# A change to a kernel

A Trainium2 kernel in raw Bass. Each change is traced through the code before it is run; then its result is given, and at the end why.

## The inputs

From the reference program:

~~~python
kernel_name = 'mk_conv_seq_d1_conv_nchw256_a8ae09'
_drawn_inputs = setup_inputs
def setup_inputs(seed: int = 0):
    np.random.seed(seed)
    _w = jnp.asarray
    def _rec_inputs():
        import jax
        import jax.numpy as jnp
        _gk = jax.random.key(seed)
        x = -0.000125 + 0.9999 * jax.random.normal(jax.random.fold_in(_gk, 1), (8, 256, 128, 128), jnp.float32)
        return x
    x = _rec_inputs()
    def _L0_conv_setup():
        import jax, jax.numpy as jnp
        import numpy as np
        M = 7
        EPS = 1e-08
        def _aniso_kernels(params):
            theta = jnp.arctan2(params[:, 0], params[:, 1]) / 2.0 + jnp.pi / 2.0
            lam1 = jnp.exp(params[:, 2])
            lam2 = 1.0 / (lam1 + EPS)
            lin = jnp.linspace(-(M // 2), M // 2, M, dtype=params.dtype)
            yy, xx = jnp.meshgrid(lin, lin, indexing='ij')
            cos_t = jnp.cos(theta)[:, None, None]
            sin_t = jnp.sin(theta)[:, None, None]
            x_rot = xx * cos_t + yy * sin_t
            y_rot = -xx * sin_t + yy * cos_t
            k = jnp.exp(-(x_rot ** 2 / (2.0 * lam1[:, None, None] ** 2) + y_rot ** 2 / (2.0 * lam2[:, None, None] ** 2)))
            return k / (k.sum(axis=(1, 2), keepdims=True) + EPS)
        key = jax.random.key(seed)
        ks = jax.random.split(key, 6)
        B, C, H, W = (8, 256, 128, 128)
        return {'x': jax.random.normal(ks[0], (B, C, H, W), dtype=jnp.float32), 'w1': jax.random.normal(ks[1], (M * M, 32), dtype=jnp.float32) * 0.1, 'b1': jnp.zeros((32,), dtype=jnp.float32), 'w2': jax.random.normal(ks[2], (32, 3), dtype=jnp.float32) * 0.1, 'b2': jnp.zeros((3,), dtype=jnp.float32), 'wr': jax.random.normal(ks[3], (256, 256), dtype=jnp.float32) * (1.0 / 16.0)}
    _L0_conv_all = _L0_conv_setup()
    _L0_conv_in = {k: v for k, v in _L0_conv_all.items() if k in ('w1', 'b1', 'w2', 'b2', 'wr', )}
    del _L0_conv_all
    return {
        "x": x,
        "L0_conv_w1": _L0_conv_in["w1"],
        "L0_conv_b1": _L0_conv_in["b1"],
        "L0_conv_w2": _L0_conv_in["w2"],
        "L0_conv_b2": _L0_conv_in["b2"],
        "L0_conv_wr": _L0_conv_in["wr"],
    }
def setup_inputs(seed=0):
    import zlib
    import numpy as np
    out = dict(_drawn_inputs(seed))
    spreads = {'L0_conv_b1': (0.0, 0.324), 'L0_conv_b2': (0.0, 0.1)}
    factors = {'L0_conv_w1': 4.141}
    for name, (base, spread) in spreads.items():
        noise = np.random.default_rng([zlib.crc32(name.encode()), seed]).standard_normal(out[name].shape)
        drawn = base * np.exp(spread * noise) if base else spread * noise
        out[name] = jnp.asarray(drawn.astype(out[name].dtype))
    for name, factor in factors.items():
        out[name] = (out[name] * factor).astype(out[name].dtype)
    return out
~~~

## The kernel

This version passes the check below. Parts that the changes do not touch are left out, as marked.

~~~python
from contextlib import ExitStack
import numpy as np
import concourse.bass as bass
from concourse import mybir
F32 = mybir.dt.float32
BF16 = mybir.dt.bfloat16
ALU = mybir.AluOpType
ACT = mybir.ActivationFunctionType
AX = mybir.AxisListType
P = 128
NB, C, H, W = 8, 256, 128, 128
KS = 7
R = 3
EPS = 1e-8
TH = 2.0 * np.pi / 128
CH = C // P
NR = 7
GROUPS = 16
TILES = 32
ROWS = H // TILES
XS = 4
OS = 3
QC = 16
HC = QC // 2
CHUNKS = C // QC
EARLY_FRONT = 4
EARLY_ROWS = 10
REPS = 6
KROWS = REPS * 2 * NR
PARTS = [(0, 0), (0, 1), (0, 2), (1, 0), (1, 1), (2, 0)]
CENTRE_PAIRS = 25
TERMS = [(0, 1, 0, 1, 1), (0, -1, 1, 1, 2), (0, 1, 0, 2, 3), (0, -1, 1, 2, 4), (0, 1, 0, 3, 5), (0, -1, 1, 3, 6),
# ... lines 33 to 37 left out
SCALES = [-1, 1, -2, 2]
def term_rounds():
    rounds, left = [], list(TERMS)
    while left:
        seen, now = set(), []
        for t in list(left):
            if t[0] not in seen:
                seen.add(t[0])
                now.append(t)
                left.remove(t)
        rounds.append(now)
    return rounds
ROUNDS = term_rounds()
def waves(sign):
    n = np.arange(P)
    s = np.where(n % 2 == 1, float(sign), 1.0)
    cols = [s]
    for q in range(1, R + 1):
        cols += [s * np.cos(TH * q * n), s * np.sin(TH * q * n)]
    return np.stack(cols, 1)
def wrapped():
    v = np.zeros((KS, NR, NR), complex)
    def wave(q, s):
        u = np.zeros(NR, complex)
        if q == 0:
            u[0] = 1
        else:
            u[2 * abs(q) - 1] = 1
            u[2 * abs(q)] = s * 1j * np.sign(q)
        return u
# ... lines 68 to 73 left out
CORNER_PAIRS = [(a, b) for a in range(R + 1, KS) for b in range(KS) if b != R]
def bf16_bits(a):
    bits = a.astype(np.float32).view(np.uint32).astype(np.uint64)
    return ((bits + 0x7FFF + ((bits >> 16) & 1)) >> 16).astype(np.uint16)
def bf16_parts(a):
    parts, rest = [], a.astype(np.float64)
    for _ in range(3):
        p = (bf16_bits(rest).astype(np.uint32) << 16).view(np.float32).astype(np.float64)
        parts.append(p)
        rest = rest - p
    return parts
def tables():
    low, nyq = waves(1), waves(-1)
    m, d = np.arange(P), np.arange(-R, R + 1)
    proj_n = np.zeros((P, 32))
    proj_n[:, 0:NR], proj_n[:, NR:2 * NR] = low, nyq
    proj_m = np.zeros((P, 32))
    proj_m[:, 0:NR] = nyq
    trig = np.stack([np.cos(TH * np.outer(d, m)), np.sin(TH * np.outer(d, m))], 1)
    xx, yy = np.zeros((P, 63)), np.zeros((P, 63))
    f = np.arange(49)
    xx[:, :49], yy[:, :49] = f % KS - R, f // KS - R
    xx[:KS, 49:56], yy[:KS, 49:56] = d[None, :], d[:, None]
    xx[:KS, 56:63], yy[:KS, 56:63] = d[:, None], d[None, :]
    v = wrapped()
    corner = np.zeros((49, len(CORNER_PAIRS), 49))
    for i, (a, b) in enumerate(CORNER_PAIRS):
        for aa, bb in ((a, b), (KS - 1 - a, KS - 1 - b)):
            t = np.einsum("rp,sq->pqrs", v[aa], v[bb]).real
            corner[:, i, :] += t.reshape(49, 49)
    e = [p.T for p in bf16_parts(nyq)]
    waves_n = np.zeros((REPS, 2, NR, P))
    waves_m = np.zeros((REPS, 2, NR, P))
    for i, (_, part) in enumerate(PARTS):
        waves_n[i, 0] = e[part]
        waves_m[i, 1] = e[part]
    waves_n, waves_m = waves_n.reshape(KROWS, P), waves_m.reshape(KROWS, P)
    f32 = lambda a: np.ascontiguousarray(a.astype(np.float32))
    bf = lambda a: np.ascontiguousarray(bf16_bits(a))
    return {
        "proj_n": f32(proj_n), "proj_m": f32(proj_m), "nyq_t": f32(nyq.T), "trig": f32(trig),
        "grid": f32(np.stack([xx, yy], 1)), "corner": f32(corner), "ident": f32(np.eye(P)),
        "ident_bf": bf(np.eye(P)), "waves_n": bf(waves_n), "waves_m": bf(waves_m),
    }
def build(nc, x, w1a, w1b, b1, w2, b2, wrt, tab, out):
    with ExitStack() as ctx:
        def sb(name, shape, dt=F32):
            return ctx.enter_context(nc.sbuf_tensor(name, shape, dt))
        def sem(name):
            return ctx.enter_context(nc.semaphore(name))
        zt = sb("zt", [P, H, C])
        xin = sb("xin", [P, XS, 1024])
        shared = sb("shared", [P, OS * 1024])
        xo = shared[:, :].rearrange("p (s f) -> p s f", s=OS)
        parts = [shared[:, i * 672:(i + 1) * 672].bitcast(BF16).rearrange("p (o k r) -> p o k r", o=QC, k=REPS)
                 for i in range(2)]
        spread = shared[0:KROWS, 1344:2368].bitcast(BF16).rearrange("p (o f) -> p o f", o=QC)
        rest = shared[:, 2368:2816].rearrange("p (s o r) -> p s o r", s=2, o=QC)
        beta = sb("beta", [P, 2 * NR, C])
        gd = sb("gd", [P, 2 * NR, C])
        dproj = sb("dproj", [P, NR, C])
        raw = sb("raw", [P, 2, 512])
        proj_n = sb("proj_n_sb", [P, 32])
        proj_m = sb("proj_m_sb", [P, 32])
        nyq_t = sb("nyq_t_sb", [NR, P])
        trig = sb("trig_sb", [KS, 2, P])
        grid = sb("grid_sb", [P, 2, 63])
        corner = sb("corner_sb", [49, len(CORNER_PAIRS), 49])
# ... lines 142 to 155 left out
        wt = sb("wt", [P, H])
# ... lines 157 to 159 left out
        taken = [0]
        def scratch(rows, n):
            taken[0] += n
            assert taken[0] <= NR * C
            return flat[0:rows, taken[0] - n:taken[0]]
# ... lines 165 to 175 left out
        ps = ctx.enter_context(nc.psum_tensor("ps", [P, 8, 512], F32))
        turned_parts = [ps[0:KROWS, 4 + i, :].bitcast(BF16).rearrange("p (o f) -> p o f", o=QC // 2) for i in range(2)]
        const_in = sem("const_in")
        const_set = sem("const_set")
        xin_in = [sem(f"xin_in{i}") for i in range(XS)]
        xres_in = [sem(f"xres_in{i}") for i in range(OS)]
        stored = [sem(f"stored{i}") for i in range(OS)]
        raw_mm, raw_sb, trn_mm, trn_sb = sem("raw_mm"), sem("raw_sb"), sem("trn_mm"), sem("trn_sb")
        z_mm, z_sb = sem("z_mm"), sem("z_sb")
        turn_mm, out_add = sem("turn_mm"), sem("out_add")
        wz_done = sem("wz_done")
        delta_done = sem("delta_done")
        gamma_done = sem("gamma_done")
        lead_set, rest_set, mid_set, low_set = sem("lead_set"), sem("rest_set"), sem("mid_set"), sem("low_set")
        split_mm, split_sb = sem("split_mm"), sem("split_sb")
# ... lines 191 to 200 left out
        kap_mm, kap_sb, init_mm, init_sb = sem("kap_mm"), sem("kap_sb"), sem("init_mm"), sem("init_sb")
        dve_step = sem("dve_step")
        shared_free = sem("shared_free")
        turn_read = sem("turn_read")
        dproj_free = sem("dproj_free")
        passed = sem("passed")
        consts = [(proj_n, tab["proj_n"]), (proj_m, tab["proj_m"]), (nyq_t, tab["nyq_t"]), (trig, tab["trig"]),
                  (grid, tab["grid"]), (corner, tab["corner"]), (ident, tab["ident"]),
                  (ident_bf, tab["ident_bf"].bitcast(BF16)), (waves_n, tab["waves_n"].bitcast(BF16)),
                  (waves_m, tab["waves_m"].bitcast(BF16)), (wrt_sb, wrt),
                  (w1a_sb, w1a), (w1b_sb, w1b), (b1_sb, b1), (w2_sb, w2), (b2_sb, b2)]
        CONST_READY = 16 * len(consts)
        TURNS = 2 * TILES
        slot_tiles = [len(range(s, TILES, OS)) for s in range(OS)]
        ring_tiles = 2 * TILES // XS
        def front_base(k):
            return k * (2 * GROUPS)
        block_ctx = ctx.enter_context(nc.Block())
        def own_wait(engine):
            engine.sem_inc(passed, 1)
        @block_ctx.sync
        def _(sp):
            for dst, src in consts:
                sp.dma_start(dst[:], src).then_inc(const_in, 16)
            def front_load(k, first):
                for u in range(TILES):
                    if u >= XS:
                        sp.wait_ge(raw_mm, front_base(k) + (u - XS) // 2 + 1)
                    elif not first:
                        sp.wait_ge(z_mm, k * TURNS - 2 * (XS - u) + 2)
                    sp.dma_start(xin[:, u % XS, :].rearrange("p (c m) -> p c m", c=8),
                                 x[k, 8 * u:8 * u + 8, :, :].rearrange("c n m -> n c m")).then_inc(xin_in[u % XS], 16)
            def mix_load(k):
                for t in range(TILES):
                    if t >= XS:
                        sp.wait_ge(z_mm, k * TURNS + 2 * (t - XS) + 2)
                    else:
                        sp.wait_ge(raw_mm, front_base(k) + (TILES + t - XS) // 2 + 1)
                    sp.dma_start(xin[:, t % XS, :].rearrange("p (h f) -> p h f", h=CH),
                                 x[k, :, ROWS * t:ROWS * (t + 1), :].rearrange("(h c) n m -> c h (n m)", h=CH))\
                      .then_inc(xin_in[t % XS], 16)
            front_load(0, True)
            mix_load(0)
            with sp.Fori(0, NB - 1) as k:
                front_load(k + 1, False)
                mix_load(k + 1)
        @block_ctx.gpsimd
        def _(pool):
            def store(k, t):
                pool.wait_ge(out_add, k * TURNS + 2 * t + 2)
                own_wait(pool)
                pool.dma_start(out[k, :, ROWS * t:ROWS * (t + 1), :].rearrange("(h c) n m -> c h (n m)", h=CH),
                               xo[:, t % OS, :].rearrange("p (h f) -> p h f", h=CH)).then_inc(stored[t % OS], 16)
            def turn_io(k):
                pool.wait_ge(corr_mm, (k + 1) * 2 * CHUNKS)
                for t in range(TILES):
                    if t >= OS:
                        pool.wait_ge(stored[t % OS], 16 * (k * slot_tiles[t % OS] + t // OS))
                    own_wait(pool)
                    pool.dma_start(xo[:, t % OS, :].rearrange("p (h f) -> p h f", h=CH),
                                   x[k, :, ROWS * t:ROWS * (t + 1), :].rearrange("(h c) n m -> c h (n m)", h=CH))\
                        .then_inc(xres_in[t % OS], 16)
                    if t >= 1:
                        store(k, t - 1)
                store(k, TILES - 1)
                for s in range(OS):
                    pool.wait_ge(stored[s], 16 * (k + 1) * slot_tiles[s])
                pool.sem_inc(shared_free, 1)
            pool.sem_inc(shared_free, 1)
            with pool.Fori(0, NB - 1) as k:
                turn_io(k)
            turn_io(NB - 1)
            for s in range(OS):
                pool.wait_ge(stored[s], 16 * NB * slot_tiles[s])
        @block_ctx.tensor
        def _(pe):
            mm = nc.tensor.matmul
            tr = nc.tensor.transpose
            def front_project(k, g):
                if g >= 1:
                    pe.wait_ge(raw_sb, front_base(k) + g)
                for j in range(4):
                    u = 2 * g + j // 2
                    if j % 2 == 0:
                        pe.wait_ge(xin_in[u % XS], 16 * (k * ring_tiles + u // XS + 1))
                    last = mm(ps[32 * j:32 * j + 32, 6, :], proj_n[:],
                              xin[:, u % XS, 512 * (j % 2):512 * (j % 2) + 512], start=True, stop=True)
                last.then_inc(raw_mm, 1)
            def front_turn(k, g):
                pe.wait_ge(raw_sb, front_base(k) + g + 1)
                if g >= 1:
                    pe.wait_ge(trn_sb, front_base(k) + g)
                for i in range(4):
                    last = tr(ps[:, 7, P * i:P * (i + 1)], raw[:, g % 2, P * i:P * (i + 1)], ident[:])
                last.then_inc(trn_mm, 1)
            def project_m(k):
                base = front_base(k) + GROUPS
                def turn(g):
                    pe.wait_ge(raw_sb, base + g + 1)
                    if g >= 2:
                        pe.wait_ge(trn_sb, base + g - 1)
                    for i in range(4):
                        last = tr(ps[:, g % 2, P * i:P * (i + 1)], raw[:, g % 2, i:512:4], ident[:])
                    last.then_inc(trn_mm, 1)
                pe.wait_ge(z_sb, (k + 1) * TURNS)
                pe.wait_ge(init_sb, (k + 1) * 4)
                for g in range(GROUPS):
                    if g >= 2:
                        pe.wait_ge(raw_sb, base + g - 1)
                    for j in range(4):
                        o = 16 * g + 4 * j
                        last = mm(ps[32 * j:32 * j + 32, 4 + g % 2, :], proj_m[:], zt[:, :, o:o + 4],
                                  start=True, stop=True)
                    last.then_inc(raw_mm, 1)
                    if g >= 1:
                        turn(g - 1)
                turn(GROUPS - 1)
            def corr(k, front_too):
                def split_turn(q, half):
                    if half == 0:
                        pe.wait_ge(low_set, k * CHUNKS + q + 1)
                    if q >= 1:
                        pe.wait_ge(split_sb, k * 2 * CHUNKS + 2 * q - 1 + half)
                    for o in range(HC):
                        last = tr(turned_parts[half][:, o, :],
                                  parts[q % 2][:, HC * half + o, :, :].rearrange("p k r -> p (k r)"), ident_bf[:])
                    last.then_inc(split_mm, 1)
                def add_up(q, half):
                    if q >= 1:
                        pe.wait_ge(corr_add, k * 2 * CHUNKS + 2 * q - 1 + half)
                    pe.wait_ge(split_sb, k * 2 * CHUNKS + 2 * q + half + 1)
                    for o in range(HC * half, HC * (half + 1)):
                        if o % 4 == 0:
                            mm(ps[:, o // 4, :], waves_m[:], spread[:, o:o + 4, :].rearrange("p o f -> p (o f)"),
                               start=True, stop=True)
                        last = mm(ps[:, o // 4, P * (o % 4):P * (o % 4 + 1)], spread[:, o, :], waves_n[:],
                                  start=False, stop=True, skip_group_check=True)
                    last.then_inc(corr_mm, 1)
                pe.wait_ge(trn_sb, front_base(k) + 2 * GROUPS)
                pe.wait_ge(turn_read, k + 1)
                for q in range(-1, CHUNKS):
                    g = EARLY_FRONT + q + 1
                    for half in range(2):
                        if q + 1 < CHUNKS:
                            split_turn(q + 1, half)
                        if q >= 0:
                            add_up(q, half)
                        if front_too and g < GROUPS:
                            (front_project, front_turn)[half](k + 1, g)
            def turn(k, t):
                for h in range(CH):
                    if t == 0:
                        if h == 0:
                            pe.wait_ge(corr_add, (k + 1) * 2 * CHUNKS)
                    else:
                        pe.wait_ge(out_add, k * TURNS + 2 * t - 1 + h)
                    for i in range(ROWS):
                        last = tr(ps[:, 2 + h, P * i:P * (i + 1)], zt[:, ROWS * t + i, P * h:P * (h + 1)], ident[:])
                    last.then_inc(turn_mm, 1)
            def mix(k, t):
                u = TILES + t
                pe.wait_ge(xin_in[u % XS], 16 * (k * ring_tiles + u // XS + 1))
                for pair in range(2):
                    if t >= 1:
                        pe.wait_ge(z_sb, k * TURNS + 2 * t - 1 + pair)
                    for i in range(2):
                        for h in range(CH):
                            row = 512 * h + P * (2 * pair + i)
                            last = mm(ps[:, pair, C * i:C * (i + 1)], xin[:, u % XS, row:row + P],
                                      wrt_sb[:, h, :], start=(h == 0), stop=(h == CH - 1))
                    last.then_inc(z_mm, 1)
            def small(k, t):
                if t == 0:
                    pe.wait_ge(trn_sb, front_base(k) + GROUPS)
                    for h in range(CH):
                        for r in range(NR):
                            last = mm(ps[:, 5, 49 * h + NR * r:49 * h + NR * (r + 1)], beta[:, r, P * h:P * (h + 1)],
                                      proj_n[:, 0:NR], start=True, stop=True)
                    last.then_inc(stat_mm, 1)
                if t < NR:
                    if t >= 1:
# ... lines 382 to 400 left out
                if t == 4:
# ... lines 402 to 404 left out
                    mm(ps[0:32, 5, 104:105], w1b_sb[:], cen[0:CENTRE_PAIRS - 1, :],
                       start=False, stop=True).then_inc(hid_mm, 1)
                if t == 5:
                    pe.wait_ge(hid_set, k + 1)
                    mm(ps[:, 5, 108:111], hid_rep, w2_sb[:], start=True, stop=False)
                    mm(ps[:, 5, 108:111], ones[0:1, :], b2_sb[:], start=False, stop=True).then_inc(par_mm, 1)
                if t == 9:
                    pe.wait_ge(kern_set, k + 1)
# ... lines 413 to 423 left out
                if t == 11:
                    pe.wait_ge(bmix_sb, (k + 1) * NR)
                    for h in range(CH):
                        for r in range(NR):
                            last = mm(ps[:, 7, 49 * h + NR * r:49 * h + NR * (r + 1)], gd[:, NR + r, P * h:P * (h + 1)],
                                      proj_m[:, 0:NR], start=True, stop=True)
                    last.then_inc(eps_mm, 1)
                if t == 12:
                    pe.wait_ge(eps_set, k + 1)
# ... lines 433 to 436 left out
                if 16 <= t < 20:
# ... lines 438 to 450 left out
                    if i >= 1:
                        pe.wait_ge(init_sb, 4 * k + i)
                    mm(ps[:, 7, 0:C * len(rows)], nyq_t[:], raw[0:NR, i % 2, 0:C * len(rows)],
                       start=True, stop=True).then_inc(init_mm, 1)
            pe.wait_ge(const_in, CONST_READY)
            pe.wait_ge(const_set, 2)
            for g in range(GROUPS):
                front_project(0, g)
                front_turn(0, g)
            for t in range(TILES):
                mix(0, t)
                small(0, t)
# ... lines 463 to 477 left out
        def _(act):
            def copy(o, i):
                return nc.scalar.activation(o, i, ACT.Copy)
            def group_to_sbuf(base, g, bank):
                act.wait_ge(raw_mm, base + g + 1)
                if g >= 2:
                    act.wait_ge(trn_mm, base + g - 1)
                copy(raw[:, g % 2, :], ps[:, bank, :]).then_inc(raw_sb, 1)
            def turned_group(base, g, bank, rows, dst):
                act.wait_ge(trn_mm, base + g + 1)
                copy(dst[:, :, 16 * g:16 * g + 16].rearrange("p r (j i) -> p r j i", j=4),
                     ps[:, bank, :].rearrange("p (i j r) -> p r j i", i=4, j=4)[:, 0:rows, :, :])\
                    .then_inc(trn_sb, 1)
            def front_group(k, g):
                group_to_sbuf(front_base(k), g, 6)
            def front_turned(k, g):
                turned_group(front_base(k), g, 7, 2 * NR, beta[:, :, :])
            def project_m(k):
                base = front_base(k) + GROUPS
                act.wait_ge(dproj_free, k + 1)
                for g in range(GROUPS):
                    group_to_sbuf(base, g, 4 + g % 2)
                    if g >= 1:
                        turned_group(base, g - 1, (g - 1) % 2, NR, dproj[:, :, :])
                turned_group(base, GROUPS - 1, (GROUPS - 1) % 2, NR, dproj[:, :, :])
            def corr(k, front_too):
                gv = gd[:, :, :].rearrange("p r o -> p o r")
                def lead(q):
                    if q >= 2:
                        act.wait_ge(split_mm, k * 2 * CHUNKS + 2 * q - 2)
                    src = gv[:, QC * q:QC * (q + 1), :].unsqueeze(2).broadcast_to([P, QC, 3, 2 * NR])
                    copy(parts[q % 2][:, :, 0:3, :], src).then_inc(lead_set, 1)
                def middle(q):
                    act.wait_ge(rest_set, k * CHUNKS + q + 1)
                    src = rest[:, q % 2, :, :].unsqueeze(2).broadcast_to([P, QC, 2, 2 * NR])
                    copy(parts[q % 2][:, :, 3:5, :], src).then_inc(mid_set, 1)
                def turned(q, half):
                    act.wait_ge(split_mm, k * 2 * CHUNKS + 2 * q + half + 1)
                    if q >= 1:
                        act.wait_ge(corr_mm, k * 2 * CHUNKS + 2 * q - 1 + half)
                    copy(spread[:, HC * half:HC * (half + 1), :], turned_parts[half]).then_inc(split_sb, 1)
                act.wait_ge(gamma_done, k + 1)
                act.wait_ge(delta_done, k + 1)
                act.wait_ge(shared_free, k + 1)
                lead(0)
                lead(1)
                middle(0)
                for q in range(-1, CHUNKS):
                    g = EARLY_FRONT + q + 1
                    if q + 1 < CHUNKS:
                        turned(q + 1, 0)
                    if front_too and EARLY_FRONT < g <= GROUPS:
                        front_turned(k + 1, g - 1)
                    if q + 2 < CHUNKS:
                        middle(q + 2)
                    if front_too and g < GROUPS:
                        front_group(k + 1, g)
                    if q + 1 < CHUNKS:
                        turned(q + 1, 1)
                    if q + 3 < CHUNKS:
                        lead(q + 3)
            def z_rows(k, t):
                for pair in range(2):
                    act.wait_ge(z_mm, k * TURNS + 2 * t + pair + 1)
                    n = ROWS * t + 2 * pair
                    copy(zt[:, n:n + 2, :], ps[:, pair, :].rearrange("p (n o) -> p n o", n=2)).then_inc(z_sb, 1)
            def small(k, t):
                if t < NR:
                    act.wait_ge(bturn_mm, k * NR + t + 1)
                    if t >= 2:
                        act.wait_ge(bmix_mm, k * NR + t - 1)
                    copy(raw[:, t % 2, 0:C], ps[:, 6, 0:C]).then_inc(bturn_sb, 1)
                if 1 <= t <= NR:
                    act.wait_ge(bmix_mm, k * NR + t)
                    copy(gd[:, NR + t - 1, :], ps[:, 4, 0:C]).then_inc(bmix_sb, 1)
                if t == 2:
                    act.wait_ge(stat_sq, k + 1)
                    nc.scalar.activation(mag, re, ACT.Sqrt).then_inc(mag_set, 1)
                if t == 5:
                    act.wait_ge(rsq_set, k + 1)
                    nc.scalar.activation(pc[:, 14:15], pc[:, 13:14], ACT.Sqrt).then_inc(rad_set, 1)
                if t == 6:
                    act.wait_ge(hsq_set, k + 1)
                    nc.scalar.activation(pc[:, 20:21], pc[:, 19:20], ACT.Sqrt).then_inc(half_set, 1)
                    nc.scalar.activation(pc[:, 27:28], pc[:, 2:3], ACT.Exp).then_inc(lam_set, 1)
                if t == 7:
                    act.wait_ge(expo_set, k + 1)
                    nc.scalar.activation(g4, g3, ACT.Exp, scale=-1.0).then_inc(exp_set, 1)
                if t == 10:
                    act.wait_ge(w_mm, k + 1)
                    copy(wt[:], ps[:, 5, 0:H]).then_inc(w_set, 1)
                if t == 12:
                    act.wait_ge(epst_mm, k + 1)
                    copy(eps_t, ps[0:49, 7, 128:384]).then_inc(epst_set, 1)
                if 16 <= t < 20:
                    i = t - 16
                    nr = len(range(2 * i, min(2 * i + 2, NR)))
                    act.wait_ge(kap_mm, 4 * k + i + 1)
                    if i >= 2:
                        act.wait_ge(init_mm, 4 * k + i - 1)
                    copy(raw[0:NR, i % 2, 0:C * nr], ps[0:NR, 6, 0:C * nr]).then_inc(kap_sb, 1)
                    act.wait_ge(init_mm, 4 * k + i + 1)
                    copy(gd[:, 2 * i:2 * i + nr, :], ps[:, 7, 0:C * nr].rearrange("p (r o) -> p r o", r=nr))\
                        .then_inc(init_sb, 1)
            for g in range(GROUPS):
                front_group(0, g)
                front_turned(0, g)
            for t in range(TILES):
                z_rows(0, t)
                small(0, t)
# ... lines 588 to 599 left out
        def _(dve):
# ... lines 601 to 603 left out
            def restart():
                dve.sem_clear(dve_step)
                step[0] = 0
            def mark(ins):
                step[0] += 1
                ins.then_inc(dve_step, 1)
            def settle():
                dve.wait_ge(dve_step, step[0])
            def link(ins):
                mark(ins)
                settle()
# ... lines 615 to 618 left out
            def col(i, j=None):
                return pc[:, i:(i + 1 if j is None else j)]
            def spectrum(k):
# ... lines 622 to 626 left out
                def grid_of(t, side):
                    a = t[:, :, 3:24].rearrange("p h (a b) -> p h a b", a=R)
                    return a[:, :, :, 4:7] if side > 0 else a[:, :, :, 2::-1]
# ... lines 630 to 642 left out
                settle()
                tt(re, re, im, ALU.add).then_inc(stat_sq, 1)
            def centre(k):
                dve.wait_ge(cen_mm, k + 1)
                cp(cen[:], ps[0:CENTRE_PAIRS, 5, 100:101]).then_inc(cen_set, 1)
            def hidden(k):
                dve.wait_ge(hid_mm, k + 1)
                link(ts(hid[:], ps[0:32, 5, 104:105], b1_sb[:], 0.0, ALU.add, ALU.max))
                ts(hid_rep, ones[:], hid[:], None, ALU.mult).then_inc(hid_set, 1)
            def direction(k):
# ... lines 653 to 661 left out
                link(tt(col(11, 13), col(9, 11), col(9, 11), ALU.mult))
                tt(col(13), col(11), col(12), ALU.add).then_inc(rsq_set, 1)
            def half_angle(k):
                dve.wait_ge(rad_set, k + 1)
                link(nc.vector.reciprocal(col(15), col(14)))
                link(ts(col(16, 18), col(9, 11), col(15), None, ALU.mult))
                link(stt(col(18), col(17), -1.0, col(17), ALU.mult, ALU.max))
                ts(col(19), col(18), 0.5, 0.5, ALU.mult, ALU.add).then_inc(hsq_set, 1)
# ... lines 670 to 699 left out
            def normalise(k):
                dve.wait_ge(exp_set, k + 1)
                link(nc.vector.tensor_reduce(col(34), g4[:, 0:49], AX.X, ALU.add))
                link(ts(col(35), col(34), EPS, None, ALU.add))
                link(nc.vector.reciprocal(col(36), col(35)))
                ts(kern, g4, col(36), None, ALU.mult).then_inc(kern_set, 1)
                dve.wait_ge(kern_set, k + 1)
            def corner_map(k):
                for i, (a, b) in enumerate(CORNER_PAIRS):
                    kv = kern[0:49, KS * a + b:KS * a + b + 1]
                    if i == 0:
                        link(ts(cmap, corner[:, 0, :], kv, None, ALU.mult))
                    elif i < len(CORNER_PAIRS) - 1:
                        link(stt(cmap, corner[:, i, :], kv, cmap, ALU.mult, ALU.add))
                    else:
                        stt(cmap, corner[:, i, :], kv, cmap, ALU.mult, ALU.add).then_inc(cmap_set, 1)
# ... lines 716 to 725 left out
            def eps_copy(k):
                dve.wait_ge(eps_mm, k + 1)
                cp(eps_sb, ps[:, 7, 0:98].rearrange("p (h f) -> p h f", h=CH)).then_inc(eps_set, 1)
            def multiply_rows(axis, src, dst_row, fresh):
                seen = set()
                for rnd in ROUNDS:
                    for row, s, part, j, p in rnd:
                        kv = kn[:, axis, SCALES.index(-s), 3 * part + j - 1:3 * part + j]
                        dst = gd[:, dst_row + row, :]
                        if fresh and row not in seen:
                            mark(ts(dst, src(p), kv, None, ALU.mult))
                        else:
                            mark(stt(dst, src(p), kv, dst, ALU.mult, ALU.add))
                        seen.add(row)
                    settle()
            def gamma(k):
                dve.wait_ge(init_sb, 4 * k + 4)
                multiply_rows(0, lambda p: gd[:, NR + p, :], 0, False)
                dve.sem_inc(gamma_done, 1)
            def delta(k):
                dve.wait_ge(trn_sb, front_base(k) + 2 * GROUPS)
                multiply_rows(1, lambda p: dproj[:, p, :], NR, True)
                dve.sem_inc(delta_done, 1)
                dve.sem_inc(dproj_free, 1)
            def weigh(k, g):
                dve.wait_ge(raw_mm, front_base(k) + GROUPS + g + 1)
                v = zt[:, :, 16 * g:16 * g + 16]
                mark(tt(v, v, wt[:].unsqueeze(2).broadcast_to([P, H, 16]), ALU.mult))
            def window(k):
                restart()
                dve.wait_ge(w_set, k + 1)
                for g in range(EARLY_ROWS):
                    weigh(k, g)
                delta(k)
            def corr(k):
                restart()
                def find_rest(q):
                    dve.wait_ge(lead_set, k * CHUNKS + q + 1)
                    if q >= 2:
                        dve.wait_ge(mid_set, k * CHUNKS + q - 1)
                        dve.wait_ge(low_set, k * CHUNKS + q - 1)
                    gv = gd[:, :, QC * q:QC * (q + 1)].rearrange("p r o -> p o r")
                    tt(rest[:, q % 2, :, :], gv, parts[q % 2][:, :, 0, :], ALU.subtract).then_inc(rest_set, 1)
                def low(q):
                    dve.wait_ge(rest_set, k * CHUNKS + q + 1)
                    dve.wait_ge(mid_set, k * CHUNKS + q + 1)
                    tt(parts[q % 2][:, :, 5, :], rest[:, q % 2, :, :], parts[q % 2][:, :, 3, :],
                       ALU.subtract).then_inc(low_set, 1)
                def add(q, half):
                    dve.wait_ge(corr_mm, (k * CHUNKS + q) * 2 + half + 1)
                    o = QC * q + HC * half
                    v = zt[:, :, o:o + HC].rearrange("p n o -> p o n")
                    tt(v, v, ps[:, 2 * half:2 * half + 2, :].rearrange("p b (o n) -> p (b o) n", n=H),
                       ALU.add).then_inc(corr_add, 1)
                find_rest(0)
                find_rest(1)
                low(0)
                for q in range(-1, CHUNKS):
                    if q >= 0:
                        if q >= EARLY_ROWS:
                            settle()
                        add(q, 0)
                    if EARLY_ROWS + q + 1 < GROUPS:
                        weigh(k, EARLY_ROWS + q + 1)
                    if q + 2 < CHUNKS:
                        low(q + 2)
                    if q >= 0:
                        add(q, 1)
                    if q + 3 < CHUNKS:
                        find_rest(q + 3)
            def out_rows(k, t):
                dve.wait_ge(xres_in[t % OS], 16 * (k * slot_tiles[t % OS] + t // OS + 1))
                for h in range(CH):
                    dve.wait_ge(turn_mm, k * TURNS + 2 * t + h + 1)
                    v = xo[:, t % OS, 512 * h:512 * (h + 1)]
                    tt(v, v, ps[:, 2 + h, :], ALU.add).then_inc(out_add, 1)
            def small(k, t):
                for at, work in ((1, spectrum), (3, centre), (4, hidden), (5, direction), (6, half_angle),
                                 (7, exponents), (8, normalise), (8, corner_map), (9, scale_tables),
                                 (11, eps_copy), (20, gamma)):
                    if t == at:
                        work(k)
# ... lines 808 to 825 left out
def kernel(x, L0_conv_w1, L0_conv_b1, L0_conv_w2, L0_conv_b2, L0_conv_wr):
# ... lines 827 to 842 left out
    aps = {n: nc.dram_tensor(f"in_{n}", a.shape, mybir.dt.from_np(a.dtype), kind="ExternalInput").ap()
           for n, a in arrays.items()}
    out = nc.dram_tensor("out", (NB, C, H, W), F32, kind="ExternalOutput").ap()
    own = {n: aps[n] for n in ("x", "w1a", "w1b", "b1", "w2", "b2", "wrt")}
    tab = {n: a for n, a in aps.items() if n not in own}
# ... lines 848 to 851 left out
~~~

## The check

Each version is built for the chip and then run in the instruction-level simulator with its race detector on. The run must end, and the outputs must be finite and agree with the reference within bounds. A version can fail by a data race, a semaphore race, a deadlock, NaN or inf, wrong values, a read of memory that it has not written, or a refusal by the build. The simulator fills memory that was never written with NaN and refuses most reads of bytes that still belong to an earlier tile.

## Change 1, to the kernel above

~~~diff
--- before.py
+++ after.py
@@ -15,7 +15,8 @@
 TH = 2.0 * np.pi / 128
 CH = C // P
 NR = 7
-GROUPS = 16
+FG = C // 32
+MG = C // 64
 TILES = 32
 ROWS = H // TILES
 XS = 4
@@ -23,8 +24,8 @@
 QC = 16
 HC = QC // 2
 CHUNKS = C // QC
-EARLY_FRONT = 4
-EARLY_ROWS = 10
+EARLY_FRONT = 2
+EARLY_ROWS = 8
 REPS = 6
 KROWS = REPS * 2 * NR
 PARTS = [(0, 0), (0, 1), (0, 2), (1, 0), (1, 1), (2, 0)]
@@ -85,10 +86,13 @@
 def tables():
     low, nyq = waves(1), waves(-1)
     m, d = np.arange(P), np.arange(-R, R + 1)
-    proj_n = np.zeros((P, 32))
-    proj_n[:, 0:NR], proj_n[:, NR:2 * NR] = low, nyq
-    proj_m = np.zeros((P, 32))
-    proj_m[:, 0:NR] = nyq
+    proj_n = np.zeros((2, P // 2, 2, 32))
+    both = np.concatenate([low, nyq], 1).reshape(P // 2, 2, 2 * NR)
+    for a in range(2):
+        proj_n[a, :, :, 16 * a:16 * a + 2 * NR] = both
+    proj_m = np.zeros((P, 4, 32))
+    for s in range(4):
+        proj_m[:, s, 8 * s:8 * s + NR] = nyq
     trig = np.stack([np.cos(TH * np.outer(d, m)), np.sin(TH * np.outer(d, m))], 1)
     xx, yy = np.zeros((P, 63)), np.zeros((P, 63))
     f = np.arange(49)
@@ -111,7 +115,7 @@
     f32 = lambda a: np.ascontiguousarray(a.astype(np.float32))
     bf = lambda a: np.ascontiguousarray(bf16_bits(a))
     return {
-        "proj_n": f32(proj_n), "proj_m": f32(proj_m), "nyq_t": f32(nyq.T), "trig": f32(trig),
+        "proj_n": f32(proj_n.reshape(P, 2, 32)), "proj_m": f32(proj_m), "low": f32(low), "nyq": f32(nyq), "nyq_t": f32(nyq.T), "trig": f32(trig),
         "grid": f32(np.stack([xx, yy], 1)), "corner": f32(corner), "ident": f32(np.eye(P)),
         "ident_bf": bf(np.eye(P)), "waves_n": bf(waves_n), "waves_m": bf(waves_m),
     }
@@ -133,8 +137,10 @@
         gd = sb("gd", [P, 2 * NR, C])
         dproj = sb("dproj", [P, NR, C])
         raw = sb("raw", [P, 2, 512])
-        proj_n = sb("proj_n_sb", [P, 32])
-        proj_m = sb("proj_m_sb", [P, 32])
+        proj_n = sb("proj_n_sb", [P, 2, 32])
+        proj_m = sb("proj_m_sb", [P, 4, 32])
+        low = sb("low_sb", [P, NR])
+        nyq = sb("nyq_sb", [P, NR])
         nyq_t = sb("nyq_t_sb", [NR, P])
         trig = sb("trig_sb", [KS, 2, P])
         grid = sb("grid_sb", [P, 2, 63])
@@ -177,10 +183,13 @@
         turned_parts = [ps[0:KROWS, 4 + i, :].bitcast(BF16).rearrange("p (o f) -> p o f", o=QC // 2) for i in range(2)]
         const_in = sem("const_in")
         const_set = sem("const_set")
-        xin_in = [sem(f"xin_in{i}") for i in range(XS)]
+        xn_in = [sem(f"xn_in{i}") for i in range(XS)]
+        xc_in = [sem(f"xc_in{i}") for i in range(XS)]
         xres_in = [sem(f"xres_in{i}") for i in range(OS)]
         stored = [sem(f"stored{i}") for i in range(OS)]
-        raw_mm, raw_sb, trn_mm, trn_sb = sem("raw_mm"), sem("raw_sb"), sem("trn_mm"), sem("trn_sb")
+        xn_used = sem("xn_used")
+        raw_mm = sem("raw_mm")
+        raw_sb, trn_mm, trn_sb = sem("raw_sb"), sem("trn_mm"), sem("trn_sb")
         z_mm, z_sb = sem("z_mm"), sem("z_sb")
         turn_mm, out_add = sem("turn_mm"), sem("out_add")
         wz_done = sem("wz_done")
@@ -204,7 +213,8 @@
         turn_read = sem("turn_read")
         dproj_free = sem("dproj_free")
         passed = sem("passed")
-        consts = [(proj_n, tab["proj_n"]), (proj_m, tab["proj_m"]), (nyq_t, tab["nyq_t"]), (trig, tab["trig"]),
+        consts = [(proj_n, tab["proj_n"]), (proj_m, tab["proj_m"]), (low, tab["low"]), (nyq, tab["nyq"]),
+                  (nyq_t, tab["nyq_t"]), (trig, tab["trig"]),
                   (grid, tab["grid"]), (corner, tab["corner"]), (ident, tab["ident"]),
                   (ident_bf, tab["ident_bf"].bitcast(BF16)), (waves_n, tab["waves_n"].bitcast(BF16)),
                   (waves_m, tab["waves_m"].bitcast(BF16)), (wrt_sb, wrt),
@@ -212,9 +222,9 @@
         CONST_READY = 16 * len(consts)
         TURNS = 2 * TILES
         slot_tiles = [len(range(s, TILES, OS)) for s in range(OS)]
-        ring_tiles = 2 * TILES // XS
+        ring_tiles = TILES // XS
         def front_base(k):
-            return k * (2 * GROUPS)
+            return k * (FG + MG)
         block_ctx = ctx.enter_context(nc.Block())
         def own_wait(engine):
             engine.sem_inc(passed, 1)
@@ -225,20 +235,23 @@
             def front_load(k, first):
                 for u in range(TILES):
                     if u >= XS:
-                        sp.wait_ge(raw_mm, front_base(k) + (u - XS) // 2 + 1)
+                        sp.wait_ge(xn_used, k * TILES + u - XS + 1)
                     elif not first:
                         sp.wait_ge(z_mm, k * TURNS - 2 * (XS - u) + 2)
-                    sp.dma_start(xin[:, u % XS, :].rearrange("p (c m) -> p c m", c=8),
-                                 x[k, 8 * u:8 * u + 8, :, :].rearrange("c n m -> n c m")).then_inc(xin_in[u % XS], 16)
+                    for a in range(2):
+                        c = 8 * u + 4 * a
+                        sp.dma_start(xin[64 * a:64 * (a + 1), u % XS, :].rearrange("p (c f) -> p c f", c=4),
+                                     x[k, c:c + 4, :, :].rearrange("c (p r) m -> p c (r m)", r=2))\
+                          .then_inc(xn_in[u % XS], 16)
             def mix_load(k):
                 for t in range(TILES):
                     if t >= XS:
                         sp.wait_ge(z_mm, k * TURNS + 2 * (t - XS) + 2)
                     else:
-                        sp.wait_ge(raw_mm, front_base(k) + (TILES + t - XS) // 2 + 1)
+                        sp.wait_ge(xn_used, k * TILES + TILES + t - XS + 1)
                     sp.dma_start(xin[:, t % XS, :].rearrange("p (h f) -> p h f", h=CH),
                                  x[k, :, ROWS * t:ROWS * (t + 1), :].rearrange("(h c) n m -> c h (n m)", h=CH))\
-                      .then_inc(xin_in[t % XS], 16)
+                      .then_inc(xc_in[t % XS], 16)
             front_load(0, True)
             mix_load(0)
             with sp.Fori(0, NB - 1) as k:
@@ -276,16 +289,17 @@
         def _(pe):
             mm = nc.tensor.matmul
             tr = nc.tensor.transpose
-            def front_project(k, g):
-                if g >= 1:
+            def front_project(k, g, tiles=range(4)):
+                if g >= 1 and 0 in tiles:
                     pe.wait_ge(raw_sb, front_base(k) + g)
-                for j in range(4):
-                    u = 2 * g + j // 2
-                    if j % 2 == 0:
-                        pe.wait_ge(xin_in[u % XS], 16 * (k * ring_tiles + u // XS + 1))
-                    last = mm(ps[32 * j:32 * j + 32, 6, :], proj_n[:],
-                              xin[:, u % XS, 512 * (j % 2):512 * (j % 2) + 512], start=True, stop=True)
-                last.then_inc(raw_mm, 1)
+                for j in tiles:
+                    u = 4 * g + j
+                    pe.wait_ge(xn_in[u % XS], 32 * (k * ring_tiles + u // XS + 1))
+                    rows = xin[:, u % XS, :].rearrange("p (c r m) -> p r c m", c=4, r=2)
+                    for r in range(2):
+                        last = mm(ps[32 * j:32 * j + 32, 6, :], proj_n[:, r, :], rows[:, r, :, :],
+                                  start=(r == 0), stop=(r == 1))
+                    last.then_inc(xn_used, 1)
             def front_turn(k, g):
                 pe.wait_ge(raw_sb, front_base(k) + g + 1)
                 if g >= 1:
@@ -294,7 +308,7 @@
                     last = tr(ps[:, 7, P * i:P * (i + 1)], raw[:, g % 2, P * i:P * (i + 1)], ident[:])
                 last.then_inc(trn_mm, 1)
             def project_m(k):
-                base = front_base(k) + GROUPS
+                base = front_base(k) + FG
                 def turn(g):
                     pe.wait_ge(raw_sb, base + g + 1)
                     if g >= 2:
@@ -304,17 +318,18 @@
                     last.then_inc(trn_mm, 1)
                 pe.wait_ge(z_sb, (k + 1) * TURNS)
                 pe.wait_ge(init_sb, (k + 1) * 4)
-                for g in range(GROUPS):
+                for g in range(MG):
                     if g >= 2:
                         pe.wait_ge(raw_sb, base + g - 1)
-                    for j in range(4):
-                        o = 16 * g + 4 * j
-                        last = mm(ps[32 * j:32 * j + 32, 4 + g % 2, :], proj_m[:], zt[:, :, o:o + 4],
-                                  start=True, stop=True)
+                    for s in range(4):
+                        for j in range(4):
+                            o = 64 * g + 16 * j + 4 * s
+                            last = mm(ps[32 * j:32 * j + 32, 4 + g % 2, :], proj_m[:, s, :], zt[:, :, o:o + 4],
+                                      start=(s == 0), stop=(s == 3))
                     last.then_inc(raw_mm, 1)
                     if g >= 1:
                         turn(g - 1)
-                turn(GROUPS - 1)
+                turn(MG - 1)
             def corr(k, front_too):
                 def split_turn(q, half):
                     if half == 0:
@@ -336,17 +351,19 @@
                         last = mm(ps[:, o // 4, P * (o % 4):P * (o % 4 + 1)], spread[:, o, :], waves_n[:],
                                   start=False, stop=True, skip_group_check=True)
                     last.then_inc(corr_mm, 1)
-                pe.wait_ge(trn_sb, front_base(k) + 2 * GROUPS)
+                pe.wait_ge(trn_sb, front_base(k) + FG + MG)
                 pe.wait_ge(turn_read, k + 1)
                 for q in range(-1, CHUNKS):
-                    g = EARLY_FRONT + q + 1
+                    g, odd = EARLY_FRONT + (q + 1) // 2, (q + 1) % 2
                     for half in range(2):
                         if q + 1 < CHUNKS:
                             split_turn(q + 1, half)
                         if q >= 0:
                             add_up(q, half)
-                        if front_too and g < GROUPS:
-                            (front_project, front_turn)[half](k + 1, g)
+                        if front_too and g < FG and not odd:
+                            front_project(k + 1, g, (2 * half, 2 * half + 1))
+                        if front_too and g < FG and odd and half:
+                            front_turn(k + 1, g)
             def turn(k, t):
                 for h in range(CH):
                     if t == 0:
@@ -358,24 +375,23 @@
                         last = tr(ps[:, 2 + h, P * i:P * (i + 1)], zt[:, ROWS * t + i, P * h:P * (h + 1)], ident[:])
                     last.then_inc(turn_mm, 1)
             def mix(k, t):
-                u = TILES + t
-                pe.wait_ge(xin_in[u % XS], 16 * (k * ring_tiles + u // XS + 1))
+                pe.wait_ge(xc_in[t % XS], 16 * (k * ring_tiles + t // XS + 1))
                 for pair in range(2):
                     if t >= 1:
                         pe.wait_ge(z_sb, k * TURNS + 2 * t - 1 + pair)
                     for i in range(2):
                         for h in range(CH):
                             row = 512 * h + P * (2 * pair + i)
-                            last = mm(ps[:, pair, C * i:C * (i + 1)], xin[:, u % XS, row:row + P],
+                            last = mm(ps[:, pair, C * i:C * (i + 1)], xin[:, t % XS, row:row + P],
                                       wrt_sb[:, h, :], start=(h == 0), stop=(h == CH - 1))
                     last.then_inc(z_mm, 1)
             def small(k, t):
                 if t == 0:
-                    pe.wait_ge(trn_sb, front_base(k) + GROUPS)
+                    pe.wait_ge(trn_sb, front_base(k) + FG)
                     for h in range(CH):
                         for r in range(NR):
                             last = mm(ps[:, 5, 49 * h + NR * r:49 * h + NR * (r + 1)], beta[:, r, P * h:P * (h + 1)],
-                                      proj_n[:, 0:NR], start=True, stop=True)
+                                      low[:], start=True, stop=True)
                     last.then_inc(stat_mm, 1)
                 if t < NR:
                     if t >= 1:
@@ -426,7 +442,7 @@
                     for h in range(CH):
                         for r in range(NR):
                             last = mm(ps[:, 7, 49 * h + NR * r:49 * h + NR * (r + 1)], gd[:, NR + r, P * h:P * (h + 1)],
-                                      proj_m[:, 0:NR], start=True, stop=True)
+                                      nyq[:], start=True, stop=True)
                     last.then_inc(eps_mm, 1)
                 if t == 12:
                     pe.wait_ge(eps_set, k + 1)
@@ -454,7 +470,7 @@
                        start=True, stop=True).then_inc(init_mm, 1)
             pe.wait_ge(const_in, CONST_READY)
             pe.wait_ge(const_set, 2)
-            for g in range(GROUPS):
+            for g in range(FG):
                 front_project(0, g)
                 front_turn(0, g)
             for t in range(TILES):
@@ -479,27 +495,28 @@
             def copy(o, i):
                 return nc.scalar.activation(o, i, ACT.Copy)
             def group_to_sbuf(base, g, bank):
-                act.wait_ge(raw_mm, base + g + 1)
                 if g >= 2:
                     act.wait_ge(trn_mm, base + g - 1)
                 copy(raw[:, g % 2, :], ps[:, bank, :]).then_inc(raw_sb, 1)
-            def turned_group(base, g, bank, rows, dst):
+            def turned_group(base, g, bank, sets, rows, dst):
                 act.wait_ge(trn_mm, base + g + 1)
-                copy(dst[:, :, 16 * g:16 * g + 16].rearrange("p r (j i) -> p r j i", j=4),
-                     ps[:, bank, :].rearrange("p (i j r) -> p r j i", i=4, j=4)[:, 0:rows, :, :])\
+                copy(dst[:, :, 4 * sets * g:4 * sets * (g + 1)].rearrange("p r (j i) -> p r j i", j=sets),
+                     ps[:, bank, :].rearrange("p (i j r) -> p r j i", i=4, j=sets)[:, 0:rows, :, :])\
                     .then_inc(trn_sb, 1)
             def front_group(k, g):
+                act.wait_ge(xn_used, k * TILES + 4 * (g + 1))
                 group_to_sbuf(front_base(k), g, 6)
             def front_turned(k, g):
-                turned_group(front_base(k), g, 7, 2 * NR, beta[:, :, :])
+                turned_group(front_base(k), g, 7, 8, 2 * NR, beta[:, :, :])
             def project_m(k):
-                base = front_base(k) + GROUPS
+                base = front_base(k) + FG
                 act.wait_ge(dproj_free, k + 1)
-                for g in range(GROUPS):
+                for g in range(MG):
+                    act.wait_ge(raw_mm, k * MG + g + 1)
                     group_to_sbuf(base, g, 4 + g % 2)
                     if g >= 1:
-                        turned_group(base, g - 1, (g - 1) % 2, NR, dproj[:, :, :])
-                turned_group(base, GROUPS - 1, (GROUPS - 1) % 2, NR, dproj[:, :, :])
+                        turned_group(base, g - 1, (g - 1) % 2, 16, NR, dproj[:, :, :])
+                turned_group(base, MG - 1, (MG - 1) % 2, 16, NR, dproj[:, :, :])
             def corr(k, front_too):
                 gv = gd[:, :, :].rearrange("p r o -> p o r")
                 def lead(q):
@@ -523,14 +540,14 @@
                 lead(1)
                 middle(0)
                 for q in range(-1, CHUNKS):
-                    g = EARLY_FRONT + q + 1
+                    g, odd = EARLY_FRONT + (q + 1) // 2, (q + 1) % 2
                     if q + 1 < CHUNKS:
                         turned(q + 1, 0)
-                    if front_too and EARLY_FRONT < g <= GROUPS:
+                    if front_too and EARLY_FRONT < g <= FG and not odd:
                         front_turned(k + 1, g - 1)
                     if q + 2 < CHUNKS:
                         middle(q + 2)
-                    if front_too and g < GROUPS:
+                    if front_too and g < FG and odd:
                         front_group(k + 1, g)
                     if q + 1 < CHUNKS:
                         turned(q + 1, 1)
@@ -579,7 +596,7 @@
                     act.wait_ge(init_mm, 4 * k + i + 1)
                     copy(gd[:, 2 * i:2 * i + nr, :], ps[:, 7, 0:C * nr].rearrange("p (r o) -> p r o", r=nr))\
                         .then_inc(init_sb, 1)
-            for g in range(GROUPS):
+            for g in range(FG):
                 front_group(0, g)
                 front_turned(0, g)
             for t in range(TILES):
@@ -743,14 +760,14 @@
                 multiply_rows(0, lambda p: gd[:, NR + p, :], 0, False)
                 dve.sem_inc(gamma_done, 1)
             def delta(k):
-                dve.wait_ge(trn_sb, front_base(k) + 2 * GROUPS)
+                dve.wait_ge(trn_sb, front_base(k) + FG + MG)
                 multiply_rows(1, lambda p: dproj[:, p, :], NR, True)
                 dve.sem_inc(delta_done, 1)
                 dve.sem_inc(dproj_free, 1)
             def weigh(k, g):
-                dve.wait_ge(raw_mm, front_base(k) + GROUPS + g + 1)
-                v = zt[:, :, 16 * g:16 * g + 16]
-                mark(tt(v, v, wt[:].unsqueeze(2).broadcast_to([P, H, 16]), ALU.mult))
+                dve.wait_ge(raw_mm, k * MG + g // (64 // QC) + 1)
+                v = zt[:, :, QC * g:QC * (g + 1)]
+                mark(tt(v, v, wt[:].unsqueeze(2).broadcast_to([P, H, QC]), ALU.mult))
             def window(k):
                 restart()
                 dve.wait_ge(w_set, k + 1)
@@ -785,7 +802,7 @@
                         if q >= EARLY_ROWS:
                             settle()
                         add(q, 0)
-                    if EARLY_ROWS + q + 1 < GROUPS:
+                    if EARLY_ROWS + q + 1 < CHUNKS:
                         weigh(k, EARLY_ROWS + q + 1)
                     if q + 2 < CHUNKS:
                         low(q + 2)
~~~

### Trace

1. Hunks in order.
 - Constants: `FG = C // 32` = 8, `MG = C // 64` = 4 replace `GROUPS`; `EARLY_FRONT` 2, `EARLY_ROWS` 8.
 - `tables`: `proj_n` becomes [128,2,32], `proj_m` [128,4,32]; `low`, `nyq` are new.
 - SBUF: larger `proj_n`, `proj_m`; new `low_sb`, `nyq_sb`.
 - Semaphores: `xin_in` splits into `xn_in`, `xc_in`; `xn_used` is new; `raw_mm` counts only the m projection.
 - Constant list; `ring_tiles` 8; `front_base` = 12k.
 - SP: two 64-partition DMAs per front tile; waits move to `xn_used`.
 - PE: `front_project` (bank 6), `project_m` (banks 4, 5), schedule in `corr`, `mix` wait, `small` operands.
 - ACT: waits, unpacking shapes, schedule in `corr`.
 - DVE: `delta` and `weigh` waits, bounds.

2. Front layout. DMA `a` of tile u puts channels 8u+4a..+3 on partitions 64a..64a+63, with p holding image rows 2p and 2p+1. `both` is reshaped (64,2,14), so its entry (p,r) is the wave at n=2p+r. Plane `a` sits at columns 16a..16a+13, the other columns being zero. `rows[:, r, :, :]` is [128,4,128], 512 moving columns, one bank. The two matmuls r=0,1 accumulate into partitions 32j..32j+31 of bank 6, so partition 32j+16a+w holds wave w of channel 8u+4a+c at column 128c+m. All 128 partitions of `xin` are written before the read.

3. Unpacking the front. `front_turn` transposes block i=c, giving column 128i+32j+16a+w. ACT reads `(i j r)` with i=4, j=8, r=16, so its index is 2j+a. The destination is 32g+4(2j+a)+i; with u=4g+j the source channel is 32g+8j+4a+i. Equal, and `0:rows` = 14 skips the padding rows. Last group g=7 ends at channel 255.

4. M projection layout. `o = 64 * g + 16 * j + 4 * s` writes partitions 32j+8s+r. ACT uses j=16, r=8, so its index is 4j+s and the channel is 64g+16j+4s+i. That matches. For g=3 the last is 192+48+12+3=255.

5. Do four open accumulation groups in one bank spoil each other? Order is s=0 for j=0..3, then s=1 and so on. The Trainium skill's PSUM page says a starting matmul clears bits only in the bank on the 32-partition quadrants it writes, and that groups in different quadrants are independent. Each j owns exactly one quadrant, so s=1..3 add to their own sums. The zero columns of the stationary operand add zero elsewhere in that quadrant.

6. Front semaphores. `xn_in` for slot u%4 receives 16 from each of two DMAs. Tile 0 needs 32, tile 4 needs 64, tile 31 needs 256; at k=1 tile 0 needs 288. Could a partial count from the next pair help an earlier wait pass? Tile u+4 is issued only after `xn_used` reaches k*32+u+1, incremented by the r=1 matmul of tile u, after its `xn_in` wait. Thus only one pair per slot is outstanding, and the wait needs its full sum.

7. Slot hand-over. `mix_load` t=0 waits for `xn_used` 32k+29, the end of tile 28 in slot 0; t=3 waits for 32k+32. The following front load u=0 for image 1 waits for `z_mm` 64-8+2=58, both pairs of mix tile 28; u=3 waits for 64. `xc_in` needs 16(8k+t//4+1): t=31 of image 0 needs 128, and eight tiles per slot supply it. Each later load follows the reader of the earlier contents.

8. Bank 6 and `raw`. `front_group(k, g)` waits for `xn_used` 32k+4(g+1), all four tiles. `front_project` for g+1 waits for `raw_sb` 12k+g+1 at tile 0; in `corr`, the call with tiles (2,3) has no such wait but follows on the PE queue, where matmuls start and complete in program order. `raw_sb` and `trn_sb` advance 8+4=12 per image, matching `front_base`. `raw` slots are rewritten from g=2 after `trn_mm` base+g-1. At the switch between front and m stages, ACT's last `turned_group` has waited for all transposes of the earlier stage.

9. `corr` schedule, image k+1. PE at q=-1 projects g=2 in halves; q=0 turns g=2; q=1 projects g=3; q=10 turns g=7. ACT at q=0 copies group 2, at q=1 unpacks it, at q=11 unpacks group 7 through `g <= FG`. Is there a cycle at q=0? PE's turn needs ACT's copy, which sits before `turned(1, 1)`. ACT before that needs `split_mm` and `corr_mm` 1 from PE's `split_turn(1, 0)` and `add_up(0, 0)`, both earlier on PE. ACT's `middle(2)` needs DVE's `find_rest(2)`, issued at its q=-1 after `lead(2)`. Everything awaited precedes the waiter. At q=1 PE's g=3 wait, `raw_sb` base+3, is met by ACT's q=0 copy.

10. M-stage waits. ACT waits for `raw_mm` 4k+g+1 before each copy. PE reuses bank 4 at g=2 after `raw_sb` base+1, and bank 0 for turn 2 after `trn_sb` base+1. `corr` begins after `trn_sb` 12k+12, which also puts the reads of banks 0, 1, 4 and 5 behind it.

11. DVE. `weigh(k, g)` covers 16 channels and waits for `raw_mm` 4k+g//4+1: g=0..3 wait 1, g=15 waits 4, so the 64 channels have been read before being overwritten. Window handles 0..7; `delta`'s `settle()` calls cover those marks before `restart`. `corr` weighs 8 at q=-1 through 15 at q=6. The first add into those channels, q=8, has `settle()` on step 8. Earlier adds touch channels settled in the window.

12. New names. `low` and `nyq` are DMA-loaded before `CONST_READY`, computed from the list's length; `tab` takes every array outside `own`. DVE's `def low(q)` is local to its `corr`, so PE's `low[:]` stays the tensor. `stat` and `eps` keep their former values.

13. Space. Growth is 128+384+28+28=568 bytes per partition. Printed large tensors: zt 131072, xin 16384, shared 12288, beta and gd 28672, dproj 7168, raw 4096 make 199680. Projections, trig, grid, corner (18 pairs, 3528), `nyq_t` and `wt` bring about 206600. The rest is declared in left-out lines, so the full total cannot be formed. Left-out main loops and parts of `small` likewise cannot be checked for old names.

14. Weighing: no printed line yields a race, cycle or wrong index. The riskiest new access is the front tile fed by two DMAs sharing a semaphore, closed by the wait on `32 * (k * ring_tiles + u // XS + 1)` and the `xn_used` gate. Remaining doubt is SBUF space and the interleaved groups. The forecast is a pass.

Verdict before the run: it passes the check (chance of passing: 80 in 100).

### Result

The version passed the check.

## Why change 1 passed

A near version read memory that it had not written, or went out of bounds:

~~~text
RuntimeError: Attempt to read data for psum tensor ps (id: 1) accessed memory that's partially uninitialized
~~~

From that version to this one:

~~~diff
--- before.py
+++ after.py
@@ -189,5 +189,6 @@
         stored = [sem(f"stored{i}") for i in range(OS)]
         xn_used = sem("xn_used")
-        raw_mm, raw_sb, trn_mm, trn_sb = sem("raw_mm"), sem("raw_sb"), sem("trn_mm"), sem("trn_sb")
+        raw_mm = sem("raw_mm")
+        raw_sb, trn_mm, trn_sb = sem("raw_sb"), sem("trn_mm"), sem("trn_sb")
         z_mm, z_sb = sem("z_mm"), sem("z_sb")
         turn_mm, out_add = sem("turn_mm"), sem("out_add")
@@ -300,6 +301,4 @@
                                   start=(r == 0), stop=(r == 1))
                     last.then_inc(xn_used, 1)
-                if 3 in tiles:
-                    pe.sem_inc(raw_mm, 1)
             def front_turn(k, g):
                 pe.wait_ge(raw_sb, front_base(k) + g + 1)
@@ -497,5 +496,4 @@
                 return nc.scalar.activation(o, i, ACT.Copy)
             def group_to_sbuf(base, g, bank):
-                act.wait_ge(raw_mm, base + g + 1)
                 if g >= 2:
                     act.wait_ge(trn_mm, base + g - 1)
@@ -507,4 +505,5 @@
                     .then_inc(trn_sb, 1)
             def front_group(k, g):
+                act.wait_ge(xn_used, k * TILES + 4 * (g + 1))
                 group_to_sbuf(front_base(k), g, 6)
             def front_turned(k, g):
@@ -514,4 +513,5 @@
                 act.wait_ge(dproj_free, k + 1)
                 for g in range(MG):
+                    act.wait_ge(raw_mm, k * MG + g + 1)
                     group_to_sbuf(base, g, 4 + g % 2)
                     if g >= 1:
@@ -766,5 +766,5 @@
                 dve.sem_inc(dproj_free, 1)
             def weigh(k, g):
-                dve.wait_ge(raw_mm, front_base(k) + FG + g // (64 // QC) + 1)
+                dve.wait_ge(raw_mm, k * MG + g // (64 // QC) + 1)
                 v = zt[:, :, QC * g:QC * (g + 1)]
                 mark(tt(v, v, wt[:].unsqueeze(2).broadcast_to([P, H, QC]), ALU.mult))
~~~

The easiest place to break is the first read of PSUM bank 6. `front_group` copies all 128 partitions, written by eight matmuls: four tiles with two accumulating matmuls each. The version keeps this right with `last.then_inc(xn_used, 1)`, attached to the second matmul of each tile, and `act.wait_ge(xn_used, k * TILES + 4 * (g + 1))`. For image 0, group 0 that wait is 4, so ACT reads only after tile 3's last matmul has completed.

The near version instead ran `pe.sem_inc(raw_mm, 1)` after tile 3, and ACT waited on `raw_mm` in `group_to_sbuf`. The rule is on the Trainium skill's PSUM page: an increment on a sequencer instruction can fire once earlier instructions are dispatched, while the matmul is still in flight; an increment attached to the matmul signals completion. The message says a read of `ps` was "partially uninitialized" but names neither instruction nor bank. The likely pair is ACT's copy of group 0 against tile 3's matmuls into partitions 96 to 127 of bank 6, never written before.

The passing run shows that the replacement cures it in the simulator.

The trace in hindsight. Steps 6 and 8 decided it: step 6 ties `xn_used` to "the r=1 matmul of tile u", and step 8 has `front_group` wait for "all four tiles", 32k+4(g+1). Neither step says why attachment to the matmul matters, and step 14 ranked the two-DMA tile as riskiest, a different place from the near fault. The result settles the doubts about SBUF space and about the interleaved accumulation groups; step 13 could not total the space because declarations are left out. The left-out main loops also ran without fault in the simulator. Behaviour on a chip was not run.

To carry over. When a change moves the signal that lets ACT read a PSUM bank, check that the increment is attached to the last matmul writing that bank or to a later matmul, or to a drain after it, and not issued as a separate `sem_inc` on the PE queue with no covering wait or drain before it.
